# A change to a kernel

A Trainium2 kernel in raw Bass. Each change is traced through the code before it is run; then its result is given, and at the end why.

## The inputs

The reference program's inputs, by name, type and shape:

~~~text
x: float32 [256, 512]
src: int32 [8192]
dst: int32 [8192]
L0_gnn_W: float32 [512, 512]
L0_gnn_b: float32 [512]
L0_gnn_diffusion_weights: float32 [4]
L0_mix_w_qkv: float32 [1536, 512]
L0_mix_w_out: float32 [512, 512]
L0_mix_gamma: float32 [512]
L0_ffn_w_gating: float32 [512, 16]
L0_ffn_w1: float32 [16, 512, 64]
L0_ffn_w2: float32 [16, 64, 512]
L1_gnn_W1: float32 [512, 512]
L1_gnn_a_src1: float32 [8, 64]
L1_gnn_a_dst1: float32 [8, 64]
L1_gnn_b1: float32 [512]
L1_gnn_g1: float32 [512]
L1_gnn_beta1: float32 [512]
L1_gnn_W2: float32 [512, 512]
L1_gnn_a_src2: float32 [1, 512]
L1_gnn_a_dst2: float32 [1, 512]
L1_gnn_b2: float32 [512]
L1_gnn_g2: float32 [512]
L1_gnn_beta2: float32 [512]
L1_mix_W_qkv: float32 [512, 1536]
L1_mix_W_out: float32 [512, 512]
L1_mix_b_out: float32 [512]
L1_ffn_Wr: float32 [512, 8]
L1_ffn_br: float32 [8]
L1_ffn_W1: float32 [8, 512, 64]
L1_ffn_b1: float32 [8, 64]
L1_ffn_W2: float32 [8, 64, 512]
L1_ffn_b2: float32 [8, 512]
~~~

## The kernel

This version passes the check below. Parts that the changes do not touch are left out, as marked.

~~~python
import concourse.bass as bass
from concourse import mybir
from contextlib import ExitStack
def gps_two_layers(nc, A, out):
    f32, bf16, f32r = mybir.dt.float32, mybir.dt.bfloat16, mybir.dt.float32r
    i32, u32 = mybir.dt.int32, mybir.dt.uint32
    ALU, ACT, AX = mybir.AluOpType, mybir.ActivationFunctionType, mybir.AxisListType
    P = 128
    N, D = A["x"].shape
    T = N // P
    C = D // P
    EDGES = A["src"].shape[0]
    ET = EDGES // P
    H, HD = 8, 64
    STEPS = A["diffusion"].shape[0] - 1
    EXPERTS = (16, 8)
# ... lines 17 to 19 left out
    EPS, GATE_EPS = 1e-5, 1e-9
    SLOPE = 0.2
    BIG = 3.0e38
# ... lines 23 to 26 left out
    with ctx:
        def sb(name, shape, dt=f32):
            return ctx.enter_context(nc.sbuf_tensor(name, shape, dt))
        def sem(name):
            return ctx.enter_context(nc.semaphore(name))
# ... lines 32 to 66 left out
        row = {n: rows[:, i, :] for i, n in enumerate(row_names)}
        diffusion = sb("diffusion", [P, STEPS + 1])
# ... lines 69 to 74 left out
        ident = sb("ident", [P, P])
        ones = sb("ones", [P, P])
        before = sb("before", [P, P])
        pick = sb("pick", [2 * H, 2 * H, P], f32r)
        spread = sb("spread", [EXPERTS[0], 8, 2, FF], f32r)
        headmask = sb("headmask", [P, C, H])
        iota_bf = sb("iota_bf", [P, N], bf16)
        iota_f = sb("iota_f", [P, EXPERTS[0]])
        minus_half = sb("minus_half", [P, T])
# ... lines 84 to 86 left out
        xa = sb("xa", [P, T, D])
        xb = sb("xb", [P, T, D])
        xn = sb("xn", [P, T, D])
        xT = sb("xT", [P, C, N])
        q = sb("q", [P, T, D])
        v = sb("v", [P, T, D])
        with nc.sbuf_tensor("xT_lo", [P, C, N], f32r) as xT_lo:
            pass
        ek = sb("ek", [P, T, D])
# ... lines 96 to 100 left out
        ctxbd = sb("ctxbd", [P, C, P])
        hr = sb("hr", [P, T, D])
        sums_i = hr[:, 0, :].bitcast(i32).rearrange("p (g n) -> p g n", g=2)
        sums = hr[:, 1, :].rearrange("p (g n) -> p g n", g=2)
        steps = sb("steps", [P, N + 1])
# ... lines 106 to 126 stand in the diff
        al = sb("al", [P, T, 2 * H])
        rows_hi = sb("rows_hi", [EXPERTS[0], 2, N], f32r)
        rows_lo = sb("rows_lo", [EXPERTS[0], 2, N], f32r)
        alT_hi, alT_lo = rows_hi[:, 1, :], rows_lo[:, 1, :]
# ... lines 131 to 135 left out
        junk = [g[:, :, :].rearrange("p t (a n) -> p (t a) n", a=2) for g in (g_a, g_b)]
        attblk = sb("attblk", [P, C, 2 * H])
        stats = sb("stats", [P, T, 6])
        mv = sb("mv", [P, T, 2])
        veps = sb("veps", [P, T])
        rstd = sb("rstd", [P, T])
        kmax = sb("kmax", [P, C])
        ksum = sb("ksum", [P, C])
# ... lines 144 to 151 stand in the diff
        prob = sb("prob", [P, T, E0])
        prob2 = sb("prob2", [P, T, E0])
        peak, total = sb("peak", [P, T]), sb("total", [P, T])
        weight, flag = sb("weight", [P, T, 2]), sb("flag", [P, T, 2])
# ... lines 156 to 162 left out
        bank = [ctx.enter_context(nc.psum_tensor(f"bank{i}", [P, 512], f32)) for i in range(8)]
        x_in, edges_in, small_in, b_down_in = [sem("x_in0"), sem("x_in1")], sem("edges_in"), sem("small_in"), sem("b_down_in")
        raw_in = [sem(f"raw_in{i}") for i in range(RAWS)]
        b_down_ready = sem("b_down_ready")
        consts, iota_ready, iota_bf_ready = sem("consts"), sem("iota_ready"), sem("iota_bf_ready")
        var_ready, rstd_ready, xn_ready = sem("var_ready"), sem("rstd_ready"), sem("xn_ready")
        xT_full, xT_ready = sem("xT_full"), [sem("xT_ready0"), sem("xT_ready1")]
        k_full, kmax_ready, ekT_ready, ek_full, ek_ready = (sem(n) for n in
            ["k_full", "kmax_ready", "ekT_ready", "ek_full", "ek_ready"])
        q_full, q_shifted, q_exp, q_ready, qT_full, qT_ready = (sem(n) for n in
            ["q_full", "q_shifted", "q_exp", "q_ready", "qT_full", "qT_ready"])
        v_full, v_ready, ctx_full, ctx_ready = (sem(n) for n in
            ["v_full", "v_ready", "ctx_full", "ctx_ready"])
        yT_full, yT_ready, o_full, mix_ready = (sem(n) for n in
            ["yT_full", "yT_ready", "o_full", "mix_ready"])
# ... lines 178 to 185 stand in the diff
            ["gate_ready", "gateT_full", "gateT_rounded", "gateT_ready", "spread_full"])
        up_full, up_ready, gated, down_full = (sem(n) for n in
            ["up_full", "up_ready", "gated", "down_full"])
        wa_full, wa_ready, al_full, al_ready, alT_full, alT_rounded, alT_ready = (sem(n) for n in
            ["wa_full", "wa_ready", "al_full", "al_ready", "alT_full", "alT_rounded", "alT_ready"])
        src_full, max_ready, mT_full, mT_rounded, mT_ready, hx_full, hx_ready = (sem(n) for n in
            ["src_full", "max_ready", "mT_full", "mT_rounded", "mT_ready", "hx_full", "hx_ready"])
        dst_full, z_ready, max_full, shifted, exp_ready, weight_ready = (sem(n) for n in
            ["dst_full", "z_ready", "max_full", "shifted", "exp_ready", "weight_ready"])
        agg_full, y_ready, elu_exp, out_ready, stored = (sem(n) for n in
            ["agg_full", "y_ready", "elu_exp", "out_ready", "stored"])
        degree_ready = sem("degree_ready")
        kinv_ready, sign_loaded = sem("kinv_ready"), sem("sign_loaded")
        xn_less_one, sum_full = sem("xn_less_one"), sem("sum_full")
        w_high, w_low = sem("w_high"), sem("w_low")
        xT_high, xT_low = sem("xT_high"), sem("xT_low")
        dve_step, pool_step = sem("dve_step"), sem("pool_step")
        xT_read = {1: (h_full, 2), 2: (up_full, 4), 3: (v_full, 4), 4: (hx_full, 4)}
        last_read = {"k0": (k_full, 2), "q0": (q_full, 2), "v0": (v_full, 2), "gnn0": (h_full, 2),
                     "out0": (o_full, 2), "w1t": (wa_full, 1), "w2t": (wa_full, 3),
                     "up0": (up_full, 4), "down0": (down_full, 2), "gat1": (hx_full, 2),
                     "k1": (k_full, 4), "q1": (q_full, 4), "v1": (v_full, 4), "out1": (o_full, 4),
# ... lines 208 to 214 left out
        def _(sp):
            for t in range(T):
                sp.dma_start(xa[:, t, :], A["x"][t * P:(t + 1) * P, :]).then_inc(x_in[t], 16)
# ... lines 218 to 223 left out
            sp.dma_start(b_down1, A["b_down1"]).then_inc(b_down_in, 16)
            sp.dma_start(w_gate[:, :, :], A["gate"]).then_inc(small_in, 16)
            sp.dma_start(diffusion[:, :], A["diffusion"].partition_broadcast(P)).then_inc(small_in, 16)
            for n in row_names:
                sp.dma_start(row[n], A[n].partition_broadcast(P)).then_inc(small_in, 16)
# ... lines 229 to 237 left out
            for t in range(T):
                sp.wait_ge(out_ready, t + 1)
                sp.dma_start(out[t * P:(t + 1) * P, :], xa[:, t, :]).then_inc(stored, 16)
# ... lines 241 to 243 left out
        def _(pool):
# ... lines 245 to 253 left out
            then(nc.gpsimd.memset(minus_half[:, :], -0.5))
            then(nc.gpsimd.memset(ident[:, :], 0.0))
            fill(ident[:, :], 0, [[-1, P]], 1)
            nc.gpsimd.memset(ctxbd[:, :, :], 0.0).then_inc(consts, 1)
            def roots(i):
                for t in range(T):
                    pool.wait_ge(var_ready, T * i + t + 1)
                    nc.gpsimd.tensor_tensor(rstd[:, t:t + 1], veps[:, t:t + 1], minus_half[:, t:t + 1], ALU.pow)\
                        .then_inc(rstd_ready, 1)
            roots(0)
# ... lines 264 to 271 left out
            fill(headmask[0:64, :, :], 0, [[2, C], [-1, H]], 0)
            fill(headmask[64:128, :, :], 1, [[2, C], [-1, H]], 0)
            pool.wait_ge(small_in, SMALLS)
            for a in range(2):
# ... lines 276 to 282 stand in the diff
            nc.gpsimd.tensor_scalar(xn[:, :, :], xn[:, :, :], -1.0, None, ALU.add).then_inc(xn_less_one, 1)
            roots(4)
            roots(5)
            roots(6)
        @block.scalar
        def _(act):
            def copy(dst, src):
                return nc.scalar.activation(dst, src, ACT.Copy)
            def xT_part(i, b):
                act.wait_ge(xT_full, T * i + 1)
                if i:
                    act.wait_ge(*xT_read[i])
                copy(xT[:, :, 0:P], bank[b][:, :].rearrange("p (c n) -> p c n", c=C)).then_inc(xT_ready[0], 1)
# ... lines 296 to 306 left out
            def mix_v(L, banks, tiles=range(T)):
                for t in tiles:
# ... lines 309 to 311 left out
                    copy(v[:, t, :], bank[banks[t]][:, :]).then_inc(v_ready, 1)
            def yT_part(L, banks, parts=range(2)):
                for j in parts:
                    act.wait_ge(yT_full, 2 * L + j + 1)
                    if L:
                        act.wait_ge(o_full, 2)
                    copy(yT[:, 2 * j:2 * j + 2, :], bank[banks[j]][:, :].rearrange("p (c n) -> p c n", c=2))\
                        .then_inc(yT_ready, 1)
            def gate_exp(L):
                act.wait_ge(shift_ready, L + 1)
                nc.scalar.activation(prob[:, :, 0:EXPERTS[L]], lg[:, :, 0:EXPERTS[L]], ACT.Exp)\
                    .then_inc(gexp_ready, 1)
            def elu(g, tiles=range(T)):
# ... lines 325 to 335 stand in the diff
            def steps_part(j0, j1):
                for j in range(j0 + 1, j1, 2):
                    if j >= RING:
                        act.wait_ge(onehot_used, j - RING + 1)
                    nc.scalar.activation(onehot[:, j % RING, P:P + N], iota_bf[:, :], ACT.Sign,
                                         bias=turn[:, j:j + 1]).then_inc(steps_ready, 1)
            for a, n in enumerate(("src", "dst")):
# ... lines 343 to 354 left out
            for t in range(T):
                act.wait_ge(ek_full, t + 1)
                copy(ek[:, t, :], bank[4 + t][:, :]).then_inc(ek_ready, 1)
            for j in range(2):
# ... lines 359 to 378 stand in the diff
            gate_exp(0)
            for m in range(8):
                if m == 6:
                    gateT_part(0, 6)
                act.wait_ge(up_full, m // 2 + 1)
                nc.scalar.activation(hid[:, m, :], half(m // 2, m % 2), ACT.Relu).then_inc(up_ready, 1)
            def hx_part(t):
                act.wait_ge(hx_full, t + 1)
                copy(hx[:, t, :, 0:HD], bank[2 + t][:, :].rearrange("p (h n) -> p h n", h=H)).then_inc(hx_ready, 1)
            def alT_part(g, b):
                k = (2 * H, 2)[g]
                act.wait_ge(alT_full, g + 1)
                copy(alT_hi[0:k, :], bank[b][0:k, 0:N]).then_inc(alT_rounded, 1)
# ... lines 392 to 396 left out
            def edge_logits(j):
                act.wait_ge(dst_full, j + 1)
                for s in range(T):
                    for h in range(2):
# ... lines 401 to 413 stand in the diff
                copy(xT_hi[:, :, t * P:(t + 1) * P], xT[:, :, t * P:(t + 1) * P]).then_inc(xT_high, 1)
            alT_part(0, 6)
            hx_part(0)
            act.wait_ge(al_full, 1)
            copy(al[:, :, :], bank[4][:, N:N + T * 2 * H].rearrange("p (t n) -> p t n", t=T)).then_inc(al_ready, 1)
# ... lines 419 to 422 left out
            copy(mT_hi[:, :], bank[2][0:2 * H, 0:N]).then_inc(mT_rounded, 1)
# ... lines 424 to 438 left out
            for t in range(T):
                act.wait_ge(ek_full, 2 + t + 1)
                copy(ek[:, t, :], bank[2 + t][:, :]).then_inc(ek_ready, 1)
            elu(0, (1,))
            act.wait_ge(wa_full, 3)
            copy(wa[:, 2, 2 * H:A2], bank[7][:, 2 * A2 + 2 * H:3 * A2]).then_inc(wa_ready, 1)
            xT_part(3, 0)
            act.wait_ge(kinv_ready, 1)
            for m in range(C):
                act.wait_ge(qT_full, 2 + m // 2 + 1)
                nc.scalar.activation(qT[:, m, :], half(4 + m // 2, m % 2), ACT.Copy,
                                     scale=kinv[:, m:m + 1]).then_inc(qT_ready, 1)
# ... lines 451 to 457 left out
            copy(al[:, :, 0:2], bank[7][:, N:N + T * 2].rearrange("p (t a) -> p t a", t=T))\
# ... lines 459 to 465 left out
            copy(mT_hi[0:1, :], bank[6][0:1, 0:N]).then_inc(mT_rounded, 1)
# ... lines 467 to 482 left out
        def _(dve):
            n = [0]
            V = nc.vector
            def go(ins):
                n[0] += 1
                ins.then_inc(dve_step, 1)
# ... lines 489 to 502 stand in the diff
                        settle(T - 1)
                    go(V.bn_stats(stats[:, t, :], src(t)))
                for t in range(T):
                    settle(T - 1)
                    go(V.bn_aggr(mv[:, t, :], stats[:, t, :]))
                for t in range(T):
                    settle(T - 1 - t)
                    if i:
                        dve.wait_ge(rstd_ready, T * (i - 1) + t + 1)
                    V.tensor_scalar(veps[:, t:t + 1], mv[:, t, 1:2], EPS, None, ALU.add).then_inc(var_ready, 1)
            def norm_rows(i, dst, src, t):
                dve.wait_ge(rstd_ready, T * i + t + 1)
                V.tensor_scalar(dst, src, mv[:, t, 0:1], rstd[:, t:t + 1], ALU.subtract, ALU.mult)\
                    .then_inc(xn_ready, 1)
            def xT_part(i, b):
                dve.wait_ge(xT_full, T * i + 2)
# ... lines 519 to 522 left out
            def k_max(L, parts=range(2)):
                for j in parts:
                    dve.wait_ge(k_full, 2 * L + j + 1)
                    V.tensor_reduce(kmax[:, 2 * j:2 * j + 2], bank[4 + j][:, :].rearrange("p (c n) -> p c n", c=2),
                                    AX.X, ALU.max, negate=True).then_inc(kmax_ready, 1)
            def bc(a, shape):
                return a.unsqueeze(len(a.shape)).broadcast_to(shape)
            def q_shift(L, banks):
                def src(t):
                    return bank[banks[t]][:, :].rearrange("p (h n) -> p h n", h=H)
                for t in range(T):
                    dve.wait_ge(q_full, 2 * L + t + 1)
                    go(V.tensor_reduce(qmax[:, t, :], src(t), AX.X, ALU.max))
                for t in range(T):
                    settle(T - 1 - t)
                    V.tensor_tensor(q[:, t, :].rearrange("p (h n) -> p h n", h=H), src(t),
                                    bc(qmax[:, t, :], [P, H, HD]), ALU.subtract).then_inc(q_shifted, 1)
# ... lines 540 to 552 left out
            def context(b):
                dve.wait_ge(ekT_ready, 4)
                go(V.reciprocal(kinv[:, :], ksum[:, :]))
                settle()
                dve.wait_ge(ctx_full, 1)
                dve.wait_ge(consts, 1)
                for r in range(2):
                    p0, p1 = r * HD, (r + 1) * HD
                    src = bank[b][p0:p1, :].rearrange("p (m n) -> p m n", m=C)[:, :, p0:p1]
                    V.tensor_tensor(ctxbd[p0:p1, :, p0:p1], src, bc(kinv[p0:p1, :], [HD, C, HD]), ALU.mult)\
                        .then_inc(ctx_ready, 1)
            def weight_low(w, c, slot, count):
                dve.wait_ge(w_high, count)
                V.tensor_tensor(w.low(c), w.at(c), high[slot].bitcast(f32), ALU.subtract).then_inc(w_low, 1)
            def gates(L, b, pb):
# ... lines 568 to 579 left out
                V.tensor_tensor(lgE, x, bc(peak[:, :], [P, T, E]), ALU.subtract).then_inc(shift_ready, 1)
# ... lines 581 to 703 left out
            go(V.tensor_copy(b_down_hi[:, :], b_down1))
            settle()
            V.tensor_tensor(b_down_lo[:, :], b_down1, b_down_hi[:, :].bitcast(f32), ALU.subtract)\
# ... lines 707 to 709 left out
            def counts():
# ... lines 711 to 716 left out
                go(V.tensor_tensor(sums[:, 1, :], steps[:, 1:N + 1], steps[:, 0:N], ALU.subtract))
# ... lines 718 to 724 left out
                go(V.scalar_tensor_tensor(far[:, :, :], count[:, :, :], FIELD, sums, ALU.mult, ALU.add))
                V.tensor_tensor(countT[:, 1, :], count[:, 0, :], count[:, 1, :], ALU.add).then_inc(countT_ready, 1)
                settle()
                V.tensor_tensor(countT[:, 0, :], far[:, 0, :], far[:, 1, :], ALU.add).then_inc(countT_ready, 1)
            counts()
            dve.wait_ge(small_in, SMALLS)
            dve.wait_ge(countT_ready, 2)
# ... lines 732 to 742 stand in the diff
                                      far[:, :, :], ALU.min, ALU.max))
            settle()
# ... lines 745 to 814 stand in the diff
                    sl = m[:, t, t * P:(t + 1) * P]
                    go(V.tensor_tensor(sl, sl, ident[:, :], ALU.add))
            settle()
            go(V.tensor_scalar(far[:, :, :], count[:, :, :], 0.0, -FAR, ALU.is_equal, ALU.mult))
            for c in range(C):
                weight_low(Weight("gat1"), c, c, 0 + c + 1)
            for c in range(C):
                weight_low(Weight("q1"), c, 4 + c, 4 + c + 1)
# ... lines 823 to 828 stand in the diff
                norm_rows(3, xn[:, t, :], xa[:, t, :], t)
            xT_part(2, 5)
            def alT_part(g, b):
                k = (2 * H, 2)[g]
                dve.wait_ge(alT_rounded, g + 1)
                V.tensor_tensor(alT_lo[0:k, :], bank[b][0:k, 0:N], alT_hi[0:k, :].bitcast(f32), ALU.subtract)\
                    .then_inc(alT_ready, 1)
            for t in range(T):
# ... lines 837 to 839 left out
                V.tensor_tensor(xT_lo[:, :, cols], xT[:, :, cols], xT_hi[:, :, cols].bitcast(f32), ALU.subtract)\
# ... lines 841 to 843 left out
            for j in range(4):
# ... lines 845 to 848 left out
                for h in range(2):
                    for t in range(T):
                        if h or t:
                            go(ins)
                        ins = V.tensor_tensor_reduce(out=junk[j % 2][:, 2 * h + t, :], in0=half(PAIR[j], h),
                                                     in1=far[:, t, :], scale=1.0, scalar=-BIG, op0=ALU.add, op1=ALU.max,
# ... lines 855 to 863 left out
            V.scalar_tensor_tensor(less[:, :, H:2 * H], al[:, :, H:2 * H], SLOPE, mx[:, :, :],
                                   ALU.mult, ALU.subtract).then_inc(max_ready, 1)
# ... lines 866 to 897 left out
            V.reciprocal(kinv[:, :], ksum[:, :]).then_inc(kinv_ready, 1)
# ... lines 899 to 905 left out
            def normal(g, t):
                dve.wait_ge(rstd_ready, T * (4 + g) + t + 1)
# ... lines 908 to 916 left out
            AGG = ((0, 6), (1, 7))
            def divided(u, t):
                heads, cols = slice(4 * u, 4 * u + 4), slice(4 * u * HD, 4 * (u + 1) * HD)
                src = bank[AGG[t][u]][:, 0:4 * (HD + 1)].rearrange("p (h n) -> p h n", h=4)
# ... lines 921 to 941 left out
            negative(0, x1g, 0).then_inc(xn_ready, 1)
            positive(0, x1g, 1)
            negative(0, x1g, 1).then_inc(xn_ready, 1)
# ... lines 945 to 947 left out
            for t in range(T):
                go(V.tensor_tensor_reduce(out=junk[0][:, t, :], in0=half(2, 0), in1=far[:, t, :],
                                          scale=1.0, scalar=-BIG, op0=ALU.add, op1=ALU.max, accum_out=mx[:, t, 0:1]))
# ... lines 951 to 964 left out
            for s in range(T):
                V.tensor_tensor(logit[:, s, 0, :], logit[:, s, 0, :], half(7, 0), ALU.subtract).then_inc(shifted, 1)
# ... lines 967 to 970 left out
            def rows_ready(t):
                dve.wait_ge(hx_full, 2 + t + 1)
                V.tensor_tensor(h2[:, t, :], bank[5 - t][:, :], row["b2"], ALU.add).then_inc(hx_ready, 1)
# ... lines 974 to 985 left out
            def spread_of(t):
# ... lines 987 to 991 left out
                dve.wait_ge(rstd_ready, T * 4 + t + 1)
                V.tensor_scalar(veps[:, t:t + 1], mv[:, t, 1:2], mx[:, t, 2:3], EPS, ALU.mult, ALU.add)\
                    .then_inc(var_ready, 1)
                go(V.scalar_tensor_tensor(g_a[:, t, :], bank[(3, 7)[t]][:, :], mv[:, t, 0:1], row["g2"],
                                          ALU.subtract, ALU.mult))
            def scaled(t):
                dve.wait_ge(rstd_ready, T * 5 + t + 1)
# ... lines 999 to 1002 left out
            def summed(t):
                settle()
                dve.wait_ge(o_full, 2 + t + 1)
# ... lines 1006 to 1024 left out
            for t in range(T):
                dve.wait_ge(down_full, 2 + t + 1)
                V.tensor_tensor(xa[:, t, :], bank[3 + t][:, :], xb[:, t, :], ALU.add).then_inc(out_ready, 1)
        @block.tensor
        def _(pe):
            mm = nc.tensor.matmul
            def product(dst, lhs, rhs, k):
                for c in range(k):
                    ins = mm(dst, lhs(c), rhs(c), start=c == 0, stop=c == k - 1)
                return ins
# ... lines 1035 to 1039 left out
            def xT_made(i, src, banks, tiles=range(T)):
                for t in tiles:
                    pe.wait_ge(xn_ready, T * i + t + 1)
                    for c in range(C):
                        ins = nc.tensor.transpose(bank[banks[t]][:, c * P:(c + 1) * P], src[:, t, c * P:(c + 1) * P],
                                                  ident[:, :])
                    ins.then_inc(xT_full, 1)
            def rows_of(name, banks, full, i, tiles=range(T)):
                w = Weight(name)
                for t in tiles:
                    pe.wait_ge(xT_ready[t], i + 1)
                    for c in range(C):
                        if t == 0:
                            pe.wait_ge(*arrived(w.unit(c)))
                        ins = mm(bank[banks[t]][:, :], xT_at(c, t), w.at(c), start=c == 0, stop=c == C - 1)
                    ins.then_inc(full, 1)
            def k_of(name, full, i, parts=range(C)):
# ... lines 1057 to 1059 left out
                for m in parts:
                    for c in range(C):
                        pe.wait_ge(*arrived(w.unit(c)))
                        ins = mm(half(4 + m // 2, m % 2), w.at(c, m * P, (m + 1) * P), xT_at(c),
                                 start=c == 0, stop=c == C - 1)
                    if m % 2:
                        ins.then_inc(full, 1)
            def ek_made(L, banks):
                for t in range(T):
                    for m in range(C):
                        ins = nc.tensor.transpose(bank[banks[t]][:, m * P:(m + 1) * P], ekT[:, m, t * P:(t + 1) * P],
                                                  ident[:, :])
                    ins.then_inc(ek_full, 1)
            def qT_made(banks):
                for j in range(2):
                    for m in (2 * j, 2 * j + 1):
                        for t in range(T):
                            o = (m % 2) * N + t * P
                            ins = nc.tensor.transpose(bank[banks[j]][:, o:o + P], q[:, t, m * P:(m + 1) * P],
                                                      ident[:, :])
                    ins.then_inc(qT_full, 1)
            def context(b):
                for m in range(C):
                    cols = slice(m * P, (m + 1) * P)
                    ins = product(bank[b][:, cols], lambda t: ek[:, t, cols], lambda t: v[:, t, cols], T)
                ins.then_inc(ctx_full, 1)
            def yT_made(L, banks):
                for m in range(C):
# ... lines 1088 to 1097 stand in the diff
            def selected(dst, selector, rows_hi, rows_lo):
                mm(dst, selector, rows_hi, start=True, stop=False)
                return mm(dst, selector, rows_lo, start=False, stop=True)
            def positions(L, b):
                E2 = 2 * EXPERTS[L]
                E = EXPERTS[L]
                pe.wait_ge(masks_ready, L + 1)
                mm(bank[b][:, 0:E2], before[:, :], mask[:, 0, 0:E2], start=True, stop=True)
                mm(bank[b][:, E2:2 * E2], ones[:, :], mask[:, 0, 0:E2], start=True, stop=False)
                mm(bank[b][:, E2:2 * E2], before[:, :], mask[:, 1, 0:E2], start=False, stop=True)
                mm(bank[b][:, 2 * E2:2 * E2 + E], ones[:, :], mask[:, 0, 0:E], start=True, stop=False)
                mm(bank[b][:, 2 * E2:2 * E2 + E], ones[:, :], mask[:, 1, 0:E], start=False, stop=True)\
                    .then_inc(pos_full, 1)
            def gate_rows(L, b):
                E = EXPERTS[L]
                pe.wait_ge(gate_ready, L + 1)
                for t in range(T):
                    ins = nc.tensor.transpose(bank[b][0:E, t * P:(t + 1) * P], gate[:, t, 0:E], ident[:, :])
                ins.then_inc(gateT_full, 1)
            def gate_spread(L, banks):
                E = EXPERTS[L]
                pe.wait_ge(gateT_ready, L + 1)
                for m in range(len(banks) * 2):
                    ins = selected(half(banks[m // 2], m % 2), spread[0:E, m, :, :].rearrange("p a f -> p (a f)"),
# ... lines 1122 to 1124 left out
            def up(name, m0, m1, part=range(C)):
                w = Weight(name)
                weights_in(w)
                for m in range(m0, m1):
                    for c in part:
                        ins = mm(half(m // 2, m % 2), w.at(c, m * P, (m + 1) * P), xT_at(c),
# ... lines 1131 to 1158 left out
            def logits(b, L, i, tiles=range(T)):
                E = EXPERTS[L]
                for t in tiles:
                    pe.wait_ge(xT_ready[t], i + 1)
                    ins = product(bank[b][:, N + t * E:N + (t + 1) * E], lambda c: xT_at(c, t),
                                  lambda c: (w_router if L else w_gate)[:, c, 0:E], C)
                if t == T - 1:
                    ins.then_inc(logits_full, 1)
            def attention_weights(g, b, kc):
                w = Weight(("w1t", "w2t")[g])
                weights_in(w)
                o = kc * A2 + (2 * H if g else 0)
                return product(bank[b][:, o:o + (2 if g else 2 * H)], lambda m: w.at(m, kc * P, (kc + 1) * P),
                               (lambda m: att2[:, :, m]) if g else (lambda m: attblk[:, m, :]), C)
            def idle_turns(b, count):
                for _ in range(count):
                    mm(half(b, 0), iota_bf[:, 0:P], iota_bf[:, :], start=True, stop=True)
            pe.wait_ge(iota_bf_ready, 1)
            idle_turns(1, 30)
            pe.wait_ge(consts, 1)
            xT_made(0, xn, (0, 1))
            idle_turns(2, 6)
            k_of("k0", k_full, 0)
            def counts(j0, j1):
                for j in range(j0, j1):
# ... lines 1184 to 1186 left out
                    ins = mm(half(2 + j % 2, 0), onehot[:, j % RING, 0:P], onehot[:, j % RING, P:P + N],
# ... lines 1188 to 1191 left out
            assert ET // 2 * P <= int(FIELD)
            counts(0, 20)
            rows_of("q0", (0, 1), q_full, 0)
            counts(20, 40)
            rows_of("v0", (6, 7), v_full, 0)
# ... lines 1197 to 1199 left out
            pe.wait_ge(q_shifted, 2)
            rows_of("gnn0", (0, 1), h_full, 0, (0,))
            pe.wait_ge(q_ready, 2)
            pe.wait_ge(ek_ready, 2)
# ... lines 1204 to 1259 stand in the diff
            positions(0, 7)
            up("up0", 4, 6)
            gate_rows(0, 6)
            up("up0", 6, 7)
            gate_spread(0, (4, 5, 7, 6))
            up("up0", 7, 8)
# ... lines 1266 to 1274 stand in the diff
            idle_turns(6, 6)
            def node_rows(g, b, i):
                k, o = ((2 * H, 0), (2, 2 * H))[g]
                narrow_rows(bank[b][0:k, 0:N], lambda c: wa[:, c, o:o + k], i).then_inc(alT_full, 1)
            def node_terms(g, b):
                k = (2 * H, 2)[g]
                for t in range(T):
                    dst, cols = bank[b][:, N + t * k:N + (t + 1) * k], slice(t * P, (t + 1) * P)
                    mm(dst, alT_hi[0:k, cols], pick[0:k, 0:k, 0], start=True, stop=False)
                    ins = mm(dst, alT_lo[0:k, cols], pick[0:k, 0:k, 0], start=False, stop=True)
# ... lines 1285 to 1288 left out
            def broadcast(b, row, rows_hi, rows_lo, full):
                for h in range(2):
                    ins = selected(half(b, h), pick[:, row + h, :], rows_hi, rows_lo)
                ins.then_inc(full, 1)
            pe.wait_ge(alT_ready, 1)
            pe.wait_ge(wa_ready, 2)
# ... lines 1295 to 1303 left out
            for t in range(T):
                ins = nc.tensor.transpose(bank[2][0:2 * H, t * P:(t + 1) * P], less[:, t, :], ident[:, :])
# ... lines 1306 to 1324 left out
            AGG = ((0, 6), (1, 7))
# ... lines 1326 to 1345 left out
            attention_weights(1, 7, 2).then_inc(wa_full, 1)
            xT_made(3, x1g, (0, 1))
            pe.wait_ge(wa_ready, 3)
# ... lines 1349 to 1382 left out
            for t in range(T):
                attn_out("out1", t).then_inc(o_full, 1)
# ... lines 1385 to 1459 left out
~~~

## The check

Each version is built for the chip and then run in the instruction-level simulator with its race detector on. The run must end, and the outputs must be finite and agree with the reference within bounds. A version can fail by a data race, a semaphore race, a deadlock, NaN or inf, wrong values, a read of memory that it has not written, or a refusal by the build. The simulator fills memory that was never written with NaN and refuses most reads of bytes that still belong to an earlier tile.

## Change 1, to the kernel above

~~~diff
--- before.py
+++ after.py
@@ -106,21 +106,25 @@
         both_hi = sb("both_hi", [P, 2, T * D], f32r)
         both_lo = sb("both_lo", [P, 2, T * D], f32r)
         high = [b[:, i, t * D:(t + 1) * D] for b in (both_hi, both_lo) for i in range(2) for t in range(T)]
-        cur_hi = both_hi[:, :, :].rearrange("p i (t n) -> p i t n", t=T)
-        cur_lo = both_lo[:, :, :].rearrange("p i (t n) -> p i t n", t=T)
-        diffused = sb("diffused", [P, T, D])
-        b_down1 = diffused[0:EXPERTS[1], 0, :]
+        def square(b, i):
+            return b[:, i, 0:T * N].rearrange("p (t n) -> p t n", t=T)
+        walk_hi, walk_lo = square(both_hi, 0), square(both_lo, 0)
+        inner_hi, inner_lo = square(both_hi, 1), square(both_lo, 1)
+        reach = xn[:, 0, :].rearrange("p (t n) -> p t n", t=T)
+        x_rows = sb("x_rows", [P, T, D])
+        b_down1 = x_rows[0:EXPERTS[1], 0, :]
         mixed = v
         count = sb("count", [P, T, N])
         countT = sb("countT", [P, T, N])
         linked = sb("linked", [P, T, N], f32r)
         far = sb("far", [P, T, N])
+        inner = far
         iota_i = far[:, 0, :].bitcast(i32)
         edges_i = far[:, 1, 0:2 * ET].bitcast(i32).rearrange("p (a j) -> p a j", a=2)
         hx = sb("hx", [P, T, H, HD + 1])
         h2 = ek
         g_a = hr
-        g_b = diffused
+        g_b = x_rows
         x1g = xn
         A2 = 2 * H + 2
         wa = sb("wa", [P, C, A2])
@@ -144,8 +148,9 @@
         kinv = sb("kinv", [P, C])
         qmax = sb("qmax", [P, T, H])
         qsum = sb("qsum", [P, T, H])
-        degree = sb("degree", [P, T])
-        degree_w = sb("degree_w", [P, STEPS, T])
+        degrees = sb("degrees", [P, 8, T])
+        degree, row_sum, degree_sq, row_sum_w, eps_degree, eps_row_sum = (degrees[:, i, :] for i in range(6))
+        degree_w = degrees[:, 6:8, :]
         E0 = EXPERTS[0]
         lg = sb("lg", [P, T, E0])
         al_slope = lg[:, :, 0:H]
@@ -178,8 +183,12 @@
         onehot_used, turn_ready, steps_ready = sem("onehot_used"), sem("turn_ready"), sem("steps_ready")
         onehot_ready, sums_full, countT_ready, count_full, linked_ready, count_ready = (sem(n) for n in
             ["onehot_ready", "sums_full", "countT_ready", "count_full", "linked_ready", "count_ready"])
-        h_full, hr_ready, cur_rounded, cur_ready, step_full, step_read = (sem(n) for n in
-            ["h_full", "hr_ready", "cur_rounded", "cur_ready", "step_full", "step_read"])
+        h_full, hr_ready, walk_rounded, walk_ready, twice_full = (sem(n) for n in
+            ["h_full", "hr_ready", "walk_rounded", "walk_ready", "twice_full"])
+        inner_made, inner_rounded, inner_ready, inner_full, reach_ready = (sem(n) for n in
+            ["inner_made", "inner_rounded", "inner_ready", "inner_full", "reach_ready"])
+        reached_full, sum_made, centred_ready, mix_scaled, xb_scaled = (sem(n) for n in
+            ["reached_full", "sum_made", "centred_ready", "mix_scaled", "xb_scaled"])
         logits_full, shift_ready, gexp_ready, masks_ready, pos_full = (sem(n) for n in
             ["logits_full", "shift_ready", "gexp_ready", "masks_ready", "pos_full"])
         gate_ready, gateT_full, gateT_rounded, gateT_ready, spread_full = (sem(n) for n in
@@ -276,7 +285,12 @@
                 then(nc.gpsimd.tensor_tensor(attblk[:, :, a * H:(a + 1) * H], headmask[:, :, :],
                                              att1[:, a, :].unsqueeze(2).broadcast_to([P, C, H]), ALU.mult))
             nc.gpsimd.memset(hx[:, :, :, HD:HD + 1], 1.0).then_inc(consts, 1)
-            roots(1)
+            for t in range(T):
+                pool.wait_ge(var_ready, T + t + 1)
+                nc.gpsimd.tensor_tensor(rstd[:, t:t + 1], veps[:, t:t + 1], minus_half[:, t:t + 1], ALU.pow)\
+                    .then_inc(rstd_ready, 1)
+                pool.wait_ge(mix_scaled, t + 1)
+                nc.gpsimd.tensor_tensor(mixed[:, t, :], mixed[:, t, :], x_rows[:, t, :], ALU.add).then_inc(mix_ready, 1)
             roots(2)
             roots(3)
             pool.wait_ge(xT_full, 6)
@@ -325,11 +339,16 @@
                 for t in tiles:
                     act.wait_ge(y_ready, T * g + t + 1)
                     nc.scalar.activation(g_b[:, t, :], g_a[:, t, :], ACT.Exp).then_inc(elu_exp, 1)
-            def diffuse(i, banks):
-                for t in range(T):
-                    act.wait_ge(step_full, T * i + t + 1)
-                    nc.scalar.activation(cur_hi[:, (i + 1) % 2, t, :], bank[banks[t]][:, :], ACT.Copy,
-                                         scale=degree[:, t:t + 1]).then_inc(cur_rounded, 1)
+            def walk_high():
+                act.wait_ge(degree_ready, 1)
+                act.wait_ge(linked_ready, 2)
+                for t in range(T):
+                    nc.scalar.activation(walk_hi[:, t, :], linked[:, t, :].bitcast(f32), ACT.Copy,
+                                         scale=degree[:, t:t + 1]).then_inc(walk_rounded, 1)
+            def inner_high():
+                for t in range(T):
+                    act.wait_ge(inner_made, t + 1)
+                    copy(inner_hi[:, t, :], inner[:, t, :]).then_inc(inner_rounded, 1)
             def gateT_part(L, b):
                 act.wait_ge(gateT_full, L + 1)
                 copy(gateT_hi[0:EXPERTS[L], :], bank[b][0:EXPERTS[L], 0:N]).then_inc(gateT_rounded, 1)
@@ -359,20 +378,18 @@
                 act.wait_ge(qT_full, j + 1)
                 copy(qT[:, 2 * j:2 * j + 2, :], bank[4 + j][:, :].rearrange("p (c n) -> p c n", c=2))\
                     .then_inc(qT_ready, 1)
-            for t in range(T):
-                act.wait_ge(hr_ready, t + 1)
-                copy(cur_hi[:, 0, t, :], hr[:, t, :]).then_inc(cur_rounded, 1)
             yT_part(0, (4, 5))
-            act.wait_ge(linked_ready, 2)
+            walk_high()
             copy(count[:, :, :], bank[3][:, :].rearrange("p (c n) -> p c n", c=T)).then_inc(count_ready, 1)
-            act.wait_ge(degree_ready, 1)
-            diffuse(0, (2, 7))
-            diffuse(1, (3, 4))
+            inner_high()
+            for t in range(T):
+                act.wait_ge(centred_ready, t + 1)
+                act.wait_ge(rstd_ready, T + t + 1)
+                nc.scalar.activation(mixed[:, t, :], mixed[:, t, :], ACT.Copy, scale=rstd[:, t:t + 1])                    .then_inc(mix_scaled, 1)
             xT_part(1, 4)
             act.wait_ge(wa_full, 1)
             copy(wa[:, :, 0:2 * H], bank[6][:, 0:C * A2].rearrange("p (c n) -> p c n", c=C)[:, :, 0:2 * H])
-            copy(wa[:, 0:2, 2 * H:A2], bank[6][:, 0:C * A2].rearrange("p (c n) -> p c n", c=C)[:, 0:2, 2 * H:A2])\
-                .then_inc(wa_ready, 1)
+            copy(wa[:, 0, 2 * H:A2], bank[6][:, 2 * H:A2]).then_inc(wa_ready, 1)
             def weight_high(w, c, slot):
                 act.wait_ge(*arrived(w.unit(c)))
                 copy(high[slot], w.at(c)).then_inc(w_high, 1)
@@ -401,13 +418,14 @@
                         hh = 2 * j + h
                         nc.scalar.activation(logit[:, s, hh, :], half((0, 6)[j % 2], h), ACT.Identity,
                                              bias=al[:, s, hh:hh + 1]).then_inc(z_ready, 1)
-            act.wait_ge(step_full, 6)
+            act.wait_ge(inner_full, T)
             for c in range(C):
                 weight_high(Weight("gat1"), c, c)
             for c in range(C):
                 weight_high(Weight("q1"), c, 4 + c)
             act.wait_ge(wa_full, 2)
-            copy(wa[:, 3, 2 * H:A2], bank[7][:, 3 * A2 + 2 * H:4 * A2]).then_inc(wa_ready, 1)
+            copy(wa[:, 1:C:2, 2 * H:A2], bank[7][:, 0:C * A2].rearrange("p (c n) -> p c n", c=C)[:, 1:C:2, 2 * H:A2])\
+                .then_inc(wa_ready, 1)
             xT_part(2, 4)
             for t in range(T):
                 act.wait_ge(xT_ready[t], 3)
@@ -489,14 +507,18 @@
                 return ins
             def settle(but=0):
                 dve.wait_ge(dve_step, n[0] - but)
-            def variance(i, t, src):
+            def variance(i, t, src, eps=EPS, by=None):
                 go(V.bn_stats(stats[:, t, :], src))
                 settle()
                 go(V.bn_aggr(mv[:, t, :], stats[:, t, :]))
                 settle()
                 if i:
                     dve.wait_ge(rstd_ready, T * (i - 1) + t + 1)
-                V.tensor_scalar(veps[:, t:t + 1], mv[:, t, 1:2], EPS, None, ALU.add).then_inc(var_ready, 1)
+                if by is None:
+                    ins = V.tensor_scalar(veps[:, t:t + 1], mv[:, t, 1:2], eps, None, ALU.add)
+                else:
+                    ins = V.tensor_scalar(veps[:, t:t + 1], mv[:, t, 1:2], by, eps, ALU.mult, ALU.add)
+                ins.then_inc(var_ready, 1)
             def variances(i, src):
                 for t in range(T):
                     if i:
@@ -732,11 +754,8 @@
             def hidden_rows(t):
                 dve.wait_ge(h_full, t + 1)
                 V.tensor_tensor(hr[:, t, :], bank[t][:, :], row["b_gnn0"], ALU.add).then_inc(hr_ready, 1)
+            go(V.tensor_scalar(far[:, :, :], countT[:, :, :], 1.0, None, ALU.min))
             hidden_rows(0)
-            context(6)
-            hidden_rows(1)
-            dve.wait_ge(countT_ready, 2)
-            go(V.tensor_scalar(far[:, :, :], countT[:, :, :], 1.0, None, ALU.min))
             settle()
             dve.wait_ge(count_full, 1)
             go(V.scalar_tensor_tensor(linked[:, :, :], bank[3][:, :].rearrange("p (c n) -> p c n", c=T), 1.0,
@@ -745,70 +764,78 @@
             for t in range(T):
                 sl = linked[:, t, t * P:(t + 1) * P]
                 V.tensor_tensor(sl, sl.bitcast(f32), ident[:, :], ALU.add).then_inc(linked_ready, 1)
+            context(6)
             dve.wait_ge(linked_ready, 2)
-            go(V.tensor_reduce(degree[:, :], linked[:, :, :].bitcast(f32), AX.X, ALU.add))
-            settle()
-            go(V.tensor_scalar(degree[:, :], degree[:, :], 1.0, None, ALU.max))
-            settle()
-            V.reciprocal(degree[:, :], degree[:, :]).then_inc(degree_ready, 1)
+            go(V.tensor_reduce(row_sum[:, :], linked[:, :, :].bitcast(f32), AX.X, ALU.add))
+            settle()
+            go(V.tensor_scalar(row_sum[:, :], row_sum[:, :], 1.0, None, ALU.max))
+            settle()
+            V.reciprocal(degree[:, :], row_sum[:, :]).then_inc(degree_ready, 1)
+            hidden_rows(1)
+            dve.wait_ge(degree_ready, 1)
+            assert STEPS == 3
+            go(V.tensor_scalar(row_sum_w[:, :], row_sum[:, :], diffusion[:, 0:1], None, ALU.mult))
+            for i in range(2):
+                go(V.tensor_scalar(degree_w[:, i, :], degree[:, :], diffusion[:, i + 2:i + 3], None, ALU.mult))
+            go(V.tensor_tensor(degree_sq[:, :], degree[:, :], degree[:, :], ALU.mult))
+            go(V.tensor_tensor(eps_row_sum[:, :], row_sum[:, :], row_sum[:, :], ALU.mult))
+            for t in range(T):
+                go(V.tensor_scalar(reach[:, t, :], linked[:, t, :].bitcast(f32), diffusion[:, 1:2], None, ALU.mult))
+            settle()
+            go(V.tensor_scalar(eps_degree[:, :], degree_sq[:, :], EPS, None, ALU.mult))
+            go(V.tensor_scalar(eps_row_sum[:, :], eps_row_sum[:, :], EPS, None, ALU.mult))
+            for t in range(T):
+                go(V.tensor_scalar(inner[:, t, :], linked[:, t, :].bitcast(f32), degree_w[:, 0, t:t + 1], None, ALU.mult))
+            for t in range(T):
+                sl = reach[:, t, t * P:(t + 1) * P]
+                go(V.scalar_tensor_tensor(sl, ident[:, :], row_sum_w[:, t:t + 1], sl, ALU.mult, ALU.add))
+            for t in range(T):
+                dve.wait_ge(walk_rounded, t + 1)
+                V.scalar_tensor_tensor(walk_lo[:, t, :], linked[:, t, :].bitcast(f32), degree[:, t:t + 1],
+                                       walk_hi[:, t, :].bitcast(f32), ALU.mult, ALU.subtract).then_inc(walk_ready, 1)
             dve.wait_ge(b_down_ready, 1)
             for t in range(T):
-                dve.wait_ge(cur_rounded, t + 1)
-                V.tensor_tensor(cur_lo[:, 0, t, :], hr[:, t, :], cur_hi[:, 0, t, :].bitcast(f32), ALU.subtract)\
-                    .then_inc(cur_ready, 1)
-            for t in range(T):
-                go(V.tensor_scalar(diffused[:, t, :], hr[:, t, :], diffusion[:, 0:1], None, ALU.mult))
-            dve.wait_ge(degree_ready, 1)
-            for i in range(STEPS):
-                go(V.tensor_scalar(degree_w[:, i, :], degree[:, :], diffusion[:, i + 1:i + 2], None, ALU.mult))
-            STEPB = ((2, 7), (3, 4), (2, 7))
-            def diffuse(i):
-                settle()
-                for t in range(T):
-                    src = bank[STEPB[i][t]][:, :]
-                    if i < STEPS - 1:
-                        dve.wait_ge(cur_rounded, T * (i + 1) + t + 1)
-                        V.scalar_tensor_tensor(cur_lo[:, (i + 1) % 2, t, :], src, degree[:, t:t + 1],
-                                               cur_hi[:, (i + 1) % 2, t, :].bitcast(f32), ALU.mult, ALU.subtract)\
-                            .then_inc(cur_ready, 1)
-                for t in range(T):
-                    add_step(i, t)
-            def add_step(i, t):
-                dve.wait_ge(step_full, T * i + t + 1)
-                V.scalar_tensor_tensor(diffused[:, t, :], bank[STEPB[i][t]][:, :], degree_w[:, i, t:t + 1],
-                                       diffused[:, t, :], ALU.mult, ALU.add).then_inc(step_read, 1)
+                go(V.tensor_scalar(x_rows[:, t, :], xa[:, t, :], row_sum[:, t:t + 1], None, ALU.mult))
+            settle()
+            for t in range(T):
+                dve.wait_ge(twice_full, t + 1)
+                V.scalar_tensor_tensor(inner[:, t, :], bank[2][:, t * N:(t + 1) * N], degree_w[:, 1, t:t + 1],
+                                       inner[:, t, :], ALU.mult, ALU.add).then_inc(inner_made, 1)
+            for t in range(T):
+                dve.wait_ge(inner_rounded, t + 1)
+                dve.wait_ge(inner_made, t + 1)
+                V.tensor_tensor(inner_lo[:, t, :], inner[:, t, :], inner_hi[:, t, :].bitcast(f32), ALU.subtract)\
+                    .then_inc(inner_ready, 1)
             def mixture(t):
                 dve.wait_ge(o_full, t + 1)
-                variance(1, t, bank[t][:, :])
-                go(V.scalar_tensor_tensor(mixed[:, t, :], bank[t][:, :], mv[:, t, 0:1], row["gamma0"],
-                                          ALU.subtract, ALU.mult))
-                settle()
-                dve.wait_ge(rstd_ready, T + t + 1)
-                V.scalar_tensor_tensor(mixed[:, t, :], mixed[:, t, :], rstd[:, t:t + 1], xa[:, t, :],
-                                       ALU.mult, ALU.add).then_inc(mix_ready, 1)
+                variance(1, t, bank[t][:, :], eps_degree[:, t:t + 1], degree_sq[:, t:t + 1])
+                V.scalar_tensor_tensor(mixed[:, t, :], bank[t][:, :], mv[:, t, 0:1], row["gamma0"],
+                                       ALU.subtract, ALU.mult).then_inc(centred_ready, 1)
             mixture(0)
-            diffuse(0)
+            for t in range(T):
+                dve.wait_ge(inner_full, t + 1)
+                V.tensor_tensor(reach[:, t, :], bank[7][:, t * N:(t + 1) * N], reach[:, t, :], ALU.add)\
+                    .then_inc(reach_ready, 1)
             mixture(1)
-            dve.wait_ge(step_read, 2)
-            diffuse(1)
-            dve.wait_ge(step_read, 4)
-            dve.wait_ge(mix_ready, 2)
-            def residual(t):
-                dve.wait_ge(step_read, 4 + t + 1)
-                go(V.scalar_tensor_tensor(xb[:, t, :], diffused[:, t, :], 0.0, mixed[:, t, :], ALU.max, ALU.add))
-                settle()
-                variance(2, t, xb[:, t, :])
-            add_step(2, 0)
-            residual(0)
-            add_step(2, 1)
-            dve.wait_ge(xT_full, 2)
+            def summed_rows(t):
+                dve.wait_ge(mix_ready, t + 1)
+                dve.wait_ge(reached_full, t + 1)
+                V.scalar_tensor_tensor(xb[:, t, :], bank[2 + t][:, :], 0.0, mixed[:, t, :], ALU.max, ALU.add)\
+                    .then_inc(sum_made, 1)
+                dve.wait_ge(sum_made, t + 1)
+            summed_rows(0)
+            variance(2, 0, xb[:, 0, :], eps_row_sum[:, 0:1])
+            summed_rows(1)
             norm_rows(2, xn[:, 0, :], xb[:, 0, :], 0)
-            residual(1)
+            variance(2, 1, xb[:, 1, :], eps_row_sum[:, 1:2])
             norm_rows(2, xn[:, 1, :], xb[:, 1, :], 1)
             xT_part(1, 5)
             gates(0, 6, 7)
             gateT_part(0, 6)
             gate_hidden(0, (4, 5, 7, 6))
+            for t in range(T):
+                dve.wait_ge(xn_ready, 2 * T + t + 1)
+                V.tensor_scalar(xb[:, t, :], xb[:, t, :], degree[:, t:t + 1], None, ALU.mult).then_inc(xb_scaled, 1)
             dve.wait_ge(count_ready, 1)
             for t in range(T):
                 for m in (count, countT):
@@ -823,6 +850,7 @@
             dve.wait_ge(xT_full, 4)
             for t in range(T):
                 dve.wait_ge(down_full, t + 1)
+                dve.wait_ge(xb_scaled, t + 1)
                 go(V.tensor_tensor(xa[:, t, :], bank[t][:, :], xb[:, t, :], ALU.add))
                 settle()
                 variance(3, t, xa[:, t, :])
@@ -1088,10 +1116,10 @@
                     ins = mm(half(banks[m // 2], m % 2), ctxbd[:, m, :], qT[:, m, :], start=True, stop=True)
                     if m % 2:
                         ins.then_inc(yT_full, 1)
-            def attn_out(name, t):
+            def attn_out(name, t, part=range(C)):
                 w = Weight(name)
                 weights_in(w)
-                for m in range(C):
+                for m in part:
                     ins = mm(bank[t][:, :], yT[:, m, t * P:(t + 1) * P], w.at(m), start=m == 0,
                              stop=m == C - 1)
                 return ins
@@ -1204,56 +1232,50 @@
             qT_made((4, 5))
             pe.wait_ge(v_ready, 2)
             context(6)
-            rows_of("gnn0", (0, 1), h_full, 0, (1,))
             pe.wait_ge(countT_ready, 2)
             for t in range(T):
                 for s in range(T):
                     ins = nc.tensor.transpose(bank[3][:, t * N + s * P:t * N + (s + 1) * P],
                                               countT[:, s, t * P:(t + 1) * P], ident[:, :])
             ins.then_inc(count_full, 1)
+            rows_of("gnn0", (0, 1), h_full, 0, (1,))
             pe.wait_ge(ctx_ready, 2)
             pe.wait_ge(qT_ready, 2)
             yT_made(0, (4, 5))
             pe.wait_ge(small_in, SMALLS)
             attention_weights(1, 6, 0)
-            def diffuse(i, banks):
+            def linked_times(b, rhs_hi, rhs_lo, full):
                 for t in range(T):
                     for s in range(T):
                         adj = linked[:, s, t * P:(t + 1) * P]
-                        mm(bank[banks[t]][:, :], adj, cur_hi[:, i % 2, s, :], start=s == 0, stop=False)
-                        ins = mm(bank[banks[t]][:, :], adj, cur_lo[:, i % 2, s, :], start=False, stop=s == T - 1)
-                    ins.then_inc(step_full, 1)
+                        mm(bank[b][:, t * N:(t + 1) * N], adj, rhs_hi[:, s, :], start=s == 0, stop=False)
+                        ins = mm(bank[b][:, t * N:(t + 1) * N], adj, rhs_lo[:, s, :], start=False, stop=s == T - 1)
+                    ins.then_inc(full, 1)
             pe.wait_ge(hr_ready, 2)
             pe.wait_ge(yT_ready, 2)
-            attn_out("out0", 0).then_inc(o_full, 1)
+            attn_out("out0", 0, range(0, 2))
             pe.wait_ge(linked_ready, 2)
-            pe.wait_ge(cur_ready, 2)
-            diffuse(0, (2, 7))
-            attn_out("out0", 1).then_inc(o_full, 1)
+            pe.wait_ge(walk_ready, 2)
+            linked_times(2, walk_hi, walk_lo, twice_full)
+            attn_out("out0", 0, range(2, C)).then_inc(o_full, 1)
+            attn_out("out0", 1, range(0, 2))
+            pe.wait_ge(inner_ready, 2)
+            linked_times(7, inner_hi, inner_lo, inner_full)
+            attn_out("out0", 1, range(2, C)).then_inc(o_full, 1)
+            pe.wait_ge(reach_ready, 2)
+            pe.wait_ge(count_ready, 1)
+            for t in range(T):
+                product(bank[2 + t][:, :], lambda s: reach[:, s, t * P:(t + 1) * P], lambda s: hr[:, s, :], T)\
+                    .then_inc(reached_full, 1)
             pe.wait_ge(consts, 2)
-            pe.wait_ge(count_ready, 1)
-            pe.wait_ge(cur_ready, 4)
-            diffuse(1, (3, 4))
-            attention_weights(1, 6, 1)
-            idle_turns(5, 9)
-            pe.wait_ge(cur_ready, 6)
-            pe.wait_ge(step_read, 2)
-            diffuse(2, (2, 7))
             attention_weights(0, 6, 0)
-            idle_turns(5, 7)
             attention_weights(0, 6, 1)
-            idle_turns(5, 7)
+            xT_made(1, xn, (4, 5), (0,))
             attention_weights(0, 6, 2)
-            idle_turns(5, 3)
-            pe.wait_ge(step_read, 4)
-            xT_made(1, xn, (4, 5), (0,))
+            logits(6, 0, 1, (0,))
+            xT_made(1, xn, (4, 5), (1,))
             attention_weights(0, 6, 3).then_inc(wa_full, 1)
-            idle_turns(5, 12)
-            xT_made(1, xn, (4, 5), (1,))
-            pe.wait_ge(mix_ready, 2)
-            pe.wait_ge(step_read, 6)
-            pe.wait_ge(wa_ready, 1)
-            logits(6, 0, 1, (0,))
+            pe.wait_ge(sum_made, 2)
             idle_turns(2, 5)
             logits(6, 0, 1, (1,))
             up("up0", 0, 4)
@@ -1266,9 +1288,10 @@
             for part in (range(0, 4), range(4, 8)):
                 for t in range(T):
                     down("down0", t, bank[t][:, :], 8, 0, False, part)
-            idle_turns(5, 6)
+            idle_turns(5, 2)
+            attention_weights(1, 7, 1)
             attention_weights(1, 7, 3).then_inc(wa_full, 1)
-            idle_turns(5, 6)
+            idle_turns(5, 2)
             xT_made(2, xn, (4, 5), (0,))
             idle_turns(5, 4)
             xT_made(2, xn, (4, 5), (1,))
~~~

### Trace

1. The diff in order.
   - Buffers: `walk_hi/lo` and `inner_hi/lo` are views of `both_hi/both_lo`. `reach` is a view of `xn[:, 0, :]`, `inner` is `far`, and `diffused` becomes `x_rows`.
   - `degrees` [P, 8, T] replaces `degree` and `degree_w`. The step semaphores are replaced by `walk_*`, `twice_full`, `inner_*`, `reach_ready`, `reached_full`, `sum_made`, `centred_ready`, `mix_scaled` and `xb_scaled`.
   - Pool: `roots(1)` becomes an inline loop that also adds `x_rows` into `mixed`.
   - ACT: `walk_high`, `inner_high`, scaling of `mixed`, new `wa` slices, and a gate on `inner_full`.
   - DVE: `variance` gains `eps` and `by`; `linked` comes before `context(6)`; then row sums, `walk_lo`, `inner`, `reach`, `summed_rows`, and a late rescale of `xb`.
   - PE: split `attn_out`, `linked_times` on banks 2 and 7, the reach product on banks 2 and 3, reordered `attention_weights` and `logits`, and `wa_ready` no longer awaited before `logits`.

2. Sizes. `T*N` = 512 fits the 1024 columns of each `both_*` row, and `reach` is 512 of D = 512. `degrees` has rows 0..5 named and 6..7 for `degree_w`. SBUF growth is tens of bytes per partition at most.

3. Is the algebra the same? Write R for the row sum, W = R⁻¹A.
   - `inner` starts as d2·W and gains d3·R⁻¹(AW), which is d3·W².
   - Bank 7 gives A·inner. With d1·A and d0·R on the diagonal, `reach` = R(d0 + d1W + d2W² + d3W³).
   - Each term is symmetric, so using it as the transposed operand is right.
   - `mixed` uses (var + EPS)/R², so its `rstd` is R times larger, and `x_rows` is xa·R. ReLU passes positive R. `variance(2)` uses EPS·R², so `xn` is unchanged.
   - `xb` is R times too large until the rescale by `degree`. The values agree.

4. Are reused bytes free?
   - `far` is rewritten after `countT_ready` 2, and `inner` is written after the `settle` that covers the linked read.
   - `reach` overwrites `xn[:, 0]` after its transpose, whose products `h_full` 2 required. `norm_rows(2, xn[:, 0, :])` follows `summed_rows(1)`, which waits `reached_full` 2.
   - `weight_high` reuses `high` after `inner_full` 2, by which point PE has read walk and inner.
   - `b_down1` aliases `x_rows`; the `b_down_ready` wait precedes the overwrite. These close.

5. Pool and ACT around `mixed`.
   - Pool t=0 waits `var_ready` 3, increments `rstd_ready` to 3, then waits `mix_scaled` 1. ACT waits `centred_ready` 1 and `rstd_ready` 3, then increments. Pool increments `mix_ready`.
   - t=1 repeats with 4 and 2. DVE's `mixture(1)` does not wait on `mix_ready`, so no cycle arises here.
   - `roots(2)` overwrites `rstd[:, 0]` after `var_ready` 5, which follows `mix_ready` 1 and thus ACT's read.

6. Early cross-engine order.
   - PE gives `count_full` before gnn0 row 1. DVE does `hidden_rows(0)`, linked, `context(6)`, then `hidden_rows(1)`, which needs `h_full` 2. PE reaches that without `ctx_ready`.
   - ACT's `walk_high` follows `yT_part`, and PE needs `ctx_ready` 2 only before `yT_made`. No cycle.

7. PSUM banks. `linked_times(2, ...)` increments `twice_full` after t=0, then writes columns 256..511 of the same bank. DVE waits `twice_full` 1 and reads columns 0..255 of bank 2. Does anything order that read after the t=1 writes?
   - Between `walk_ready` 2 and the read DVE has only its own `x_rows` work, so nothing does.
   - The bytes are disjoint, but the Trainium skill's PSUM page says two engines on one bank and quadrant collide at any address if they overlap in time. Bank 7 with `inner_full` has the same shape. This is a possible conflict that depends on timing.

8. The removed `pe.wait_ge(wa_ready, 1)`. ACT reads bank 6 columns 0..71 after `wa_full` 1, while PE may write `logits(6, 0, 1, (1,))` at columns 272 and up. PE waits `sum_made` 2 and `xT_ready[1]` 2, both from DVE. ACT's `wa` copies are not ordered against it, so this too is a bank conflict possible only on timing.

9. The late rescale: `dve.wait_ge(xn_ready, 2 * T + t + 1)`. With T = 2 it needs 5 for t=0 and 6 for t=1. What is `xn_ready` there?
   - The first normalisation gives 2, as `xT_made(0, xn, ...)` waits 1 and 2.
   - `norm_rows(2, ...)` twice gives 3 and 4, matching `xT_made(1, ...)`, which waits `T * 1 + t + 1` = 3 and 4.
   - The next increments are `norm_rows(3, xn[:, t, :], xa[:, t, :], t)`, giving 5 and 6, matching `xT_made(2, ...)`. Then `negative(0, x1g, ...)` gives 7 and 8, matching `xT_made(3, ...)`.

10. Could left-out lines have raised the count by two more? Then the waits of 3 and 4 in `xT_made(1, ...)` would pass before `norm_rows(2)` wrote `xn`, and the original would race. The chain 2, 4, 6, 8 agrees with every printed wait, so the value at the rescale is 4.

11. Who can supply the fifth increment? `norm_rows(3)` is on the DVE queue itself, after the rescale, in the loop that waits `down_full` and `xb_scaled`. DVE blocks at 5 and never issues it. PE may go on through `down0`, then stops in `xT_made(2, ...)` on the same `xn_ready` 5. Pool's `roots(3)` waits `var_ready` 7, also behind DVE. The wait is met by no other engine, so the cycle holds on every schedule.

12. Other changes after that point. The `wa` slices match their producers: kc 0 of the second group is read from bank 6, and kc 1 and 3 from bank 7 with `attention_weights(1, 7, 1)` added before `wa_full` 2. These do not alter the finding.

13. Weighing. The bank 2, 7 and 6 overlaps are met earlier but need their accesses to coincide, and their bytes are disjoint. The rescale's wait for 5 while `xn_ready` is 4, on the queue that would produce the fifth, is certain. The forecast is that the run stops there and does not end.

Verdict before the run: it deadlocks (chance of passing: 4 in 100).

### Result

The version failed with a data race.

~~~text
PsumBankConflict: PSUM bank conflict (core 0): DVE READ(bank2) and the earlier PE WRITE(bank2) both use PSUM bank 2, partitions 0-31, and nothing orders them: the earlier instruction is PE instruction #194 and engine DVE is only synchronized with PE instructions through #190.
Prior Instruction I-1654 :  PE Matmult out=[dt.float32@bank2_set+256:[[512, 128], [1, 256]]] in=[dt.float32r@both_lo_set+256:[[2048, 128], [1, 256]], dt.float32r@linked_set+384:[[512, 128], [1, 128]]] start_tensor_calc=False stop_tensor_calc=True tile_size=(128, 128) tile_position=(0, 0)  update:S[twice_full]++1
Current Instruction I-786 : DVE TensorScalarPtr wait:S[twice_full]>=1 out=[dt.float32@far_set:[[512, 128], [1, 256]]] in=[dt.float32@bank2_set:[[512, 128], [1, 256]], dt.float32@degrees_set+14:[[16, 128], [1, 1]], dt.float32@far_set:[[512, 128], [1, 256]]] op0=AluOpType.mult reverse0=False op1=AluOpType.add reverse1=False apply_transpose=False is_tensor_scalar_addr=False is_scalar_tensor_tensor=True is_tensor_tensor_scan=False negate_second_output=False  update:S[inner_made]++1
~~~

## Trying a fix

Step 7 found this: DVE I-786, released by `twice_full` 1, reads bank 2 beside PE #194 (I-1654), while DVE knows PE only through #190. Both readers must await the bank's last write. Steps 8 and 11 hold too: `wa_ready` and the rescale's count need mending.

~~~diff
--- before.py
+++ after.py
@@ -799,5 +799,5 @@
             settle()
             for t in range(T):
-                dve.wait_ge(twice_full, t + 1)
+                dve.wait_ge(twice_full, T)
                 V.scalar_tensor_tensor(inner[:, t, :], bank[2][:, t * N:(t + 1) * N], degree_w[:, 1, t:t + 1],
                                        inner[:, t, :], ALU.mult, ALU.add).then_inc(inner_made, 1)
@@ -814,5 +814,5 @@
             mixture(0)
             for t in range(T):
-                dve.wait_ge(inner_full, t + 1)
+                dve.wait_ge(inner_full, T)
                 V.tensor_tensor(reach[:, t, :], bank[7][:, t * N:(t + 1) * N], reach[:, t, :], ALU.add)\
                     .then_inc(reach_ready, 1)
@@ -835,5 +835,5 @@
             gate_hidden(0, (4, 5, 7, 6))
             for t in range(T):
-                dve.wait_ge(xn_ready, 2 * T + t + 1)
+                dve.wait_ge(xn_ready, T + t + 1)
                 V.tensor_scalar(xb[:, t, :], xb[:, t, :], degree[:, t:t + 1], None, ALU.mult).then_inc(xb_scaled, 1)
             dve.wait_ge(count_ready, 1)
@@ -1277,4 +1277,5 @@
             attention_weights(0, 6, 3).then_inc(wa_full, 1)
             pe.wait_ge(sum_made, 2)
+            pe.wait_ge(wa_ready, 1)
             idle_turns(2, 5)
             logits(6, 0, 1, (1,))
~~~

Each `linked_times` issues both halves without needing DVE between them, so waiting for T orders the bank reads and adds no cycle. `wa_ready` 1 needs only `wa_full` 1, issued earlier on PE. The rescale now asks for 3 and 4, which `norm_rows(2, ...)` supplies. The remaining risk is another unordered access in the later, partly unseen code, or a numerical bound; both seem smaller than the closed faults. Chance of passing: 80 in 100.

The patched version passed the check.

The pass confirms the four hunks together, on the simulator and not on a chip; no hunk was tested alone. The waits for `T` cure the reported race and its bank 7 twin. They give up the overlap of DVE's first-tile read with PE's second tile. Separate banks per tile, where a bank is free, would also remove the conflict, as would a PE wait for DVE's first read before the second tile, so "must await the bank's last write" is too strong. The try's "`wa_ready` 1 needs only `wa_full` 1" leaves out that ACT must first pass `xT_part(1, 4)`. The algebra and the split `attn_out` stay.

## Why change 1 failed

The deciding rule is in the Trainium skill's PSUM page: accesses by two engines are kept apart by bank and 32-partition quadrant, whatever the columns.

Before the change `step_full` was counted per tile too, but `STEPB = ((2, 7), (3, 4), (2, 7))` gave each tile its own bank.

A run on a chip could go wrong. PE goes straight on to t=1 after the increment, and if DVE reads then, the skill page describes error 1004 and mostly wrong data in the read. Whether the two overlap on a given run is timing.

The trace in hindsight. Step 7 found the exact pair, but step 13 ranked it wrongly: the overlaps "are met earlier but need their accesses to coincide". The check runs a race detector, and step 7 had already established that nothing orders the read after t=1's writes. Such a pair is reported without any overlap in time, and it comes well before the late `xb` rescale in DVE's program. Disjoint bytes gave no cover, as step 7 itself cited.

The deadlock of steps 9 to 11 holds on recount: `xn_ready` stands at 4, the wait asks for 5, and `norm_rows(3, ...)` is later on the same queue. It was never seen in a run, being hidden behind the race. The patched version waits for `T + t + 1`, which is 3 and 4.

Step 8's bank 6 conflict also stands on the printed lines, and no run showed it. The patched version puts `pe.wait_ge(wa_ready, 1)` back before `logits(6, 0, 1, (1,))`. That wait closes no cycle: ACT's copies come after its `xT_part(1, 4)`, whose `xT_ready[0]` PE has already awaited in `logits(6, 0, 1, (0,))`, and then need only `wa_full` 1, which PE has already issued.

To carry over. When a change packs tiles that had separate PSUM banks into one bank, check that every access to a shared bank and quadrant by another engine is ordered against the writes of all its tiles. The reader can wait for the last tile's increment, or the later write can wait for the read. Rank an unordered pair met early above a certain deadlock met later, since the race detector needs no overlap in time.
